# A change to a kernel

A Trainium2 kernel in raw Bass. Each change is traced through the code before it is run; then its result is given, and at the end why.

## The inputs

From the reference program:

~~~python
kernel_name = 'mk_decoder_preln_d2_seqx_r4_7eca59'
~~~

The reference program's inputs, by name, type and shape:

~~~text
x: float32 [2, 1024, 256]
ctx_768: float32 [2, 154, 192]
L0_attn_Wqkv: float32 [16, 256, 48]
L0_attn_bqkv: float32 [16, 48]
L0_attn_Wout: float32 [256, 256]
L0_attn_bout: float32 [256]
L0_xattn_Wq: float32 [256, 1024]
L0_xattn_Wk: float32 [192, 1024]
L0_xattn_Wv: float32 [192, 1024]
L0_xattn_Wo: float32 [1024, 256]
L0_xattn_bo: float32 [256]
L0_ffn_w_shared_in: float32 [256, 512]
L0_ffn_w_shared_out: float32 [256, 256]
L0_ffn_w1_shared: float32 [256, 512]
L0_ffn_w2: float32 [8, 256, 256]
L0_ffn_w_gate: float32 [256, 8]
L0_ffn_gate_bias: float32 [8]
L1_attn_w_i: float32 [256, 256]
L1_attn_w_f: float32 [256, 256]
L1_attn_w_g: float32 [256, 256]
L1_attn_w_o: float32 [256, 256]
L1_attn_nw_i: float32 [256]
L1_attn_nw_f: float32 [256]
L1_attn_nw_g: float32 [256]
L1_attn_nw_o: float32 [256]
L1_attn_g_norm_w: float32 [256]
L1_xattn_Wq: float32 [256, 256]
L1_xattn_bq: float32 [256]
L1_xattn_Wk: float32 [192, 256]
L1_xattn_bk: float32 [256]
L1_xattn_Wv: float32 [192, 256]
L1_xattn_bv: float32 [256]
L1_xattn_Wo: float32 [256, 256]
L1_xattn_bo: float32 [256]
L1_ffn_W_in: float32 [256, 256]
L1_ffn_b_in: float32 [256]
L1_ffn_W_gate: float32 [256, 8]
L1_ffn_b_gate: float32 [8]
L1_ffn_W1: float32 [8, 256, 1024]
L1_ffn_b1: float32 [8, 1024]
L1_ffn_W2: float32 [8, 1024, 256]
L1_ffn_b2: float32 [8, 256]
L1_ffn_W_out: float32 [256, 256]
L1_ffn_b_out: float32 [256]
~~~

## The kernel

This version passes the check below. Parts that the changes do not touch are left out, as marked.

~~~python
from contextlib import ExitStack
import concourse.bass as bass
from concourse import mybir
ALU = mybir.AluOpType
ACT = mybir.ActivationFunctionType
AX = mybir.AxisListType
F32 = mybir.dt.float32
F32R = mybir.dt.float32r
BF16 = mybir.dt.bfloat16
U32 = mybir.dt.uint32
P = 128
B = 2
# ... lines 13 to 15 left out
NT = N // P
# ... lines 17 to 19 left out
DH = D // H
M = 154
# ... lines 22 to 25 left out
VW = 32
HPU = 4
# ... lines 28 to 31 left out
def raw(ap):
    return ap.bitcast(F32) if ap.dtype == F32R else ap
class Signal:
    def __init__(self, sem):
        self.sem = sem
        self.base = 0
    def at(self, n):
        return self.base + n
# ... lines 40 to 43 left out
        self.sem, self.base, self.n = signal.sem, signal.base, 0
# ... lines 45 to 47 left out
class Core:
# ... lines 49 to 58 left out
        self.ps = ctx.enter_context(nc.psum_tensor("ps", [P, 8, 512], F32))
        self.rowstat = Measure(self, ctx)
    def sb(self, ctx, name, shape, dt):
        self.named[name] = self.named.get(name, 0) + 1
        if self.named[name] > 1:
            name = f"{name}_{self.named[name]}"
        return ctx.enter_context(self.nc.sbuf_tensor(name, shape, dt))
    def sig(self, name):
        if name not in self.signals:
            k = len(self.signals)
            if k == len(self.semaphores):
                self.semaphores.append(Signal(self.ctx.enter_context(self.nc.semaphore(f"signal{k}"))))
            self.signals[name] = self.semaphores[k]
        return self.signals[name]
# ... lines 73 to 136 left out
            dve.wait_ge(self.s["turned"].sem, self.s["turned"].at(2 * g + 2))
# ... lines 138 to 145 left out
            act.wait_ge(self.s["turned"].sem, self.s["turned"].at(2 * g + 1))
# ... lines 147 to 157 left out
                last.then_inc(self.s["turned"].sem, 1)
# ... lines 159 to 161 left out
    def done(self, turned=True):
# ... lines 163 to 165 left out
def front(c, ct, v_all, scr_q, scr_k, attention):
    nc, ps = c.nc, c.ps
    wqkv, bqkv = c.arg["L0_attn_Wqkv"], c.arg["L0_attn_bqkv"]
    G = NT // 4
    with ExitStack() as ctx:
        def sb(name, shape, dt=F32):
            return c.sb(ctx, "fr_" + name, shape, dt)
# ... lines 173 to 183 left out
        measured, averaged, eps_in, rooted, inverted, shifted, normal, turned, c_turned, c_set, xt_act, xt_dve = (
            c.sig("fr_" + k) for k in ("measured", "averaged", "eps_in", "rooted", "inverted", "shifted", "normal",
                                       "turned", "c_turned", "c_set", "xt_act", "xt_dve"))
        mm, s_full, s_high, s_rest, s_mid, s_low, v_set = (
            c.sig("fr_" + k) for k in ("mm", "full", "high", "rest", "mid", "low", "v_set"))
        sent = attention.sent
        blocks = [(i, m) for m in range(KD) for i in range(2)]
        NC = N // 512
        steps = [(m, g) for m in range(len(blocks)) for g in range(NC)]
        NS = len(steps)
# ... lines 194 to 407 left out
class SelfAttention:
# ... lines 409 to 417 left out
        def sb(name, shape, dt=F32):
            return c.sb(ctx, "sa_" + name, shape, dt)
# ... lines 420 to 423 left out
    def stage(self, sp, u):
        b, g = UNITS[u]
        slot, done = u % self.SLOTS, self.staged[u % self.SLOTS]
        rows = slice(HPU * DH * g, HPU * DH * (g + 1))
# ... lines 428 to 437 left out
        for sb in range(HBLK * SUBS[k][1], HBLK * SUBS[k][1] + HBLK):
# ... lines 439 to 452 left out
    def order(self):
# ... lines 454 to 464 left out
        area, bank = [0.0] * self.AREAS, [0.0] * self.EXPS
        uses = exped = 0
        parts, rows, step_end, copied, weighed = {}, {}, {}, {}, []
# ... lines 468 to 534 left out
    def run(self):
        c, ps, o_tok = self.c, self.c.ps, self.o_tok
        with ExitStack() as ctx:
            def sb(name, shape, dt=F32):
                return c.sb(ctx, "sa_" + name, shape, dt)
# ... lines 540 to 546 left out
            filled, freed, s_chain, s_parts, scored, exped, weighed, copied, inverted, joined, selected = (
# ... lines 548 to 567 left out
            with c.nc.Block() as block:
# ... lines 569 to 624 left out
                def _(pe):
# ... lines 626 to 668 left out
                    def weigh(k, kb):
                        b, g = UNITS[SUBS[k][0]]
                        if kb == 0 and k:
                            pe.wait_ge(copied.sem, copied.at(k))
# ... lines 673 to 682 left out
                    def out(k, _):
                        to = take(use["out", k, 0])
                        pe.wait_ge(copied.sem, copied.at(k + 1))
# ... lines 686 to 700 left out
                def _(act):
# ... lines 702 to 710 left out
                    def copy_out(k):
# ... lines 712 to 714 left out
                        act.activation(o_raw[:, k % 2, :], ps[:, self.OUT_BANK, :], ACT.Copy).then_inc(copied.sem, 1)
# ... lines 716 to 763 left out
            for x, n in ([(filled, total), (freed, total), (s_chain, self.chained), (s_parts, NSUB), (scored, chunk0[-1]),
                          (exped, chunk0[-1]), (weighed, step0[-1]), (copied, NSUB), (inverted, NSUB), (joined, len(UNITS)), (selected, HBLK * NSUB)]
                         + [(x, 16 * PARTS * len(range(i, NSUB, self.NEGS))) for i, x in enumerate(rows_in)]):
# ... lines 767 to 790 left out
def project_out(c, ct, weights, cross):
    nc, ps = c.nc, c.ps
    o_tok, out_w, wk, wv, wq, wo = weights.o_tok, weights.out_w, weights.wk, weights.wv, weights.wq, weights.wo
    W, HB, MB, OB = cross.width, cross.hb, cross.blocks, cross.outs
    KB, cols = B * M, 512
    ln = cross.ln
    vjobs = [(b, n0) for b in range(B) for n0 in range(0, H * W, cols)]
    NV = len(vjobs)
    with ExitStack() as ctx:
        ot = c.sb(ctx, "po_ot", [P, 2, KD * P], F32)
# ... lines 801 to 808 stand in the diff
            def _(sp):
                sp.dma_start(cross.bb[:, :], c.arg["L0_xattn_bo"].rearrange("(a b) -> a b", a=1).partition_broadcast(P)
                             ).then_inc(bo_in.sem, 16)
                sp.wait_ge(bo_in.sem, bo_in.at(16))
            @block.gpsimd
            def _(pool):
                pool.wait_ge(weights.out_in.sem, weights.out_in.at(32))
# ... lines 816 to 823 stand in the diff
                    pool.wait_ge(q_low.sem, q_low.at(2 * k + 1))
                    pool.tensor_tensor(cross.wql[:, k, :], wq[:, k, :], raw(cross.wqh[:, k, :]), ALU.subtract
                                       ).then_inc(q_low.sem, 1)
                for i in range(2):
                    a = slice(OB // 2 * i, OB // 2 * i + OB // 2)
                    pool.wait_ge(o_high.sem, o_high.at(i + 1))
                    pool.tensor_tensor(cross.wol[:, a, :], wo[:, a, :], raw(cross.woh[:, a, :]), ALU.subtract
                                       ).then_inc(o_low.sem, 1)
            @block.tensor
            def _(pe):
                def turn(t):
                    if t >= 2:
                        pe.wait_ge(copied.sem, copied.at(t - 1))
# ... lines 837 to 843 left out
                for t in range(NT):
                    if t + 1 < NT:
                        turn(t + 1)
                    pe.wait_ge(copied.sem, copied.at(t + 1))
                    if t >= 2:
                        pe.wait_ge(added.sem, added.at(t - 1))
# ... lines 850 to 852 left out
                    last.then_inc(mm.sem, 1)
                pe.wait_ge(weights.kv_in.sem, weights.kv_in.at(64))
                for u, (b, n0) in enumerate(vjobs):
                    if u >= 2:
                        pe.wait_ge(added.sem, added.at(NT - 3 + u))
# ... lines 858 to 860 left out
                    last.then_inc(vmm.sem, 1)
                for m in range(MB):
                    if m >= 4:
                        pe.wait_ge(k_low.sem, k_low.at(m - 3))
                    for k in range(2):
                        last = pe.matmul(ps[:, m % 4, 0:KB], wk[:, k, P * m:P * m + P], ct[:, k, :],
                                         start=(k == 0), stop=(k == 1))
                    last.then_inc(kmm.sem, 1)
                    if m in (1, 3):
                        b = m // 2
                        pe.wait_ge(v_set.sem, v_set.at(b + 1))
                        for j in range(4):
                            for k in range(2):
                                last = pe.matmul(ps[VW * j:VW * j + REST, bank(b), 0:QUADS * W],
                                                 ct[:, k, M * b + MAIN:M * b + M],
                                                 wv[:, k, :].rearrange("p (g j e) -> p j g e", j=4, e=W)[:, j, :, :],
                                                 start=(k == 0), stop=(k == 1))
                        last.then_inc(vmm.sem, 1)
            @block.scalar
            def _(act):
                def split(i):
                    if i < KD:
                        if i == 0:
                            act.wait_ge(weights.q_in.sem, weights.q_in.at(16 * KD))
                        act.activation(cross.wqh[:, i, :], wq[:, i, :], ACT.Copy, scale=W ** -0.5).then_inc(q_high.sem, 1)
                    else:
                        a = slice(OB // 2 * (i - KD), OB // 2 * (i - KD) + OB // 2)
                        if i == KD:
                            act.wait_ge(weights.o_in.sem, weights.o_in.at(16))
                        act.activation(cross.woh[:, a, :], wo[:, a, :], ACT.Copy).then_inc(o_high.sem, 1)
                for t in range(NT):
                    act.wait_ge(turned.sem, turned.at(t + 1))
                    if t >= 2:
                        act.wait_ge(mm.sem, mm.at(t - 1))
                    act.activation(ot[:, t % 2, :], ps[:, 2 * (t % 2), 0:KD * P], ACT.Copy).then_inc(copied.sem, 1)
                    if t in (3, 6, 9, 12):
                        split(t // 3 - 1)
                for u, (b, n0) in enumerate(vjobs):
                    act.wait_ge(vmm.sem, vmm.at(u + 1))
                    h0, hn = n0 // W, cols // W
# ... lines 901 to 913 stand in the diff
                for t in range(NT):
                    dve.wait_ge(mm.sem, mm.at(t + 1))
                    dve.wait_ge(biased.sem, biased.at(t + 1))
                    dve.tensor_tensor(c.x[:, t, :], ps[:, 4 + t % 2, 0:D], c.x[:, t, :], ALU.add).then_inc(added.sem, 1)
                    if t:
                        c.rowstat.tile(dve, t - 1, added, t)
# ... lines 920 to 934 stand in the diff
                            dve.wait_ge(r_zero.sem, r_zero.at(1))
                        dve.wait_ge(vmm.sem, vmm.at(NV + b + 1))
                        for j in range(4):
                            rows = slice(VW * j, VW * j + REST)
                            src = ps[rows, 4 + (b + 2) % 4, 0:QUADS * W].rearrange("p (g e) -> p g e", g=QUADS)
                            dve.tensor_copy(cross.vr[rows, b, :, j, 0:W], src).then_inc(r_set.sem, 1)
# ... lines 941 to 947 stand in the diff
E8 = 8
class Route:
    def __init__(self, c, ctx, name, normalized, weight):
        self.c, self.normalized, self.weight = c, normalized, weight
        self.bias = c.sb(ctx, name + "_bias", [P, E8], F32)
        self.logits = c.sb(ctx, name + "_logits", [P, NT, E8], F32)
# ... lines 954 to 959 left out
        self.filled, self.shifted, self.exped, self.chain, self.weighted = (
            c.sig(k) for k in ("rt_logits", "rt_shifted", "rt_exp", "rt_chain", "rt_weighted"))
        self.bank = 7
# ... lines 963 to 971 left out
    def vector(self, dve):
        def rows(a):
# ... lines 974 to 976 left out
        ps = self.c.ps[:, self.bank, 0:NT * E8].rearrange("p (t e) -> p t e", e=E8)
# ... lines 978 to 983 left out
        dve.tensor_tensor(self.logits[:, :, :], self.logits[:, :, :], rows(top), ALU.subtract).then_inc(self.shifted.sem, 1)
# ... lines 985 to 990 left out
        dve.tensor_tensor(probs[:, :, :], self.exps[:, :, :], rows(inverse), ALU.mult).then_inc(link.sem, 1)
# ... lines 992 to 1003 left out
        for j in range(2):
            dve.tensor_tensor(self.pick[:, j, :, :], iota, rows(self.index_f[:, :, j]), ALU.is_equal).then_inc(link.sem, 1)
# ... lines 1006 to 1023 left out
def ffn_shared(c):
    nc, ps = c.nc, c.ps
    NC, HB = N // 512, D // P
    with ExitStack() as ctx:
# ... lines 1028 to 1039 left out
        pair, s_silu, s_full, s_high, s_low, out, added = (
# ... lines 1041 to 1045 left out
        with nc.Block() as block:
# ... lines 1047 to 1059 left out
            def _(pe):
# ... lines 1061 to 1075 left out
                def outputs(g):
# ... lines 1077 to 1081 left out
                    for t in range(4):
                        cols = slice(P * t, P * t + P)
                        for q in range(OUTS):
                            n = OUTS * (4 * g + t) + q
                            if n >= 4:
                                pe.wait_ge(added.sem, added.at(n - 3))
# ... lines 1088 to 1101 left out
            def _(act):
# ... lines 1103 to 1106 left out
                for k in range(HB):
                    act.activation(w2_high[:, k, :], w2[:, k, :], ACT.Copy).then_inc(w2_h.sem, 1)
                def high(n):
# ... lines 1110 to 1113 left out
                    act.activation(hid[:, g % 2, net, m, 0, :], full[:, n % 2, :], ACT.Copy).then_inc(s_high.sem, 1)
# ... lines 1115 to 1124 left out
            def _(dve):
# ... lines 1126 to 1129 left out
                def low(n):
                    g, net, m = pairs[n]
                    dve.wait_ge(s_high.sem, s_high.at(n + 1))
                    dve.tensor_tensor(hid[:, g % 2, net, m, 1, :], full[:, n % 2, :],
                                                hid[:, g % 2, net, m, 0, :].bitcast(F32), ALU.subtract).then_inc(s_low.sem, 1)
# ... lines 1135 to 1183 left out
def recurrent(c):
    nc, ps = c.nc, c.ps
# ... lines 1186 to 1191 left out
    with ExitStack() as ctx:
        def sb(name, shape, dt=F32):
            return c.sb(ctx, "hg_" + name, shape, dt)
# ... lines 1195 to 1220 left out
        def at(eng, name, n):
            eng.wait_ge(s[name].sem, s[name].at(n))
        def back_out(t):
            return ps[:, BACK, 0:D]
        with nc.Block() as block:
# ... lines 1226 to 1289 left out
                    last.then_inc(s["turned"].sem, 1)
# ... lines 1291 to 1429 left out
            def _(dve):
# ... lines 1431 to 1439 left out
                def rows(t):
# ... lines 1441 to 1542 left out
                                                 ALU.mult, ALU.add).then_inc(s["added"].sem, 1)
                        if o:
                            c.rowstat.tile(dve, o - 1, s["added"], o)
                        if o == NT - 1:
                            c.rowstat.tile(dve, o, s["added"], NT)
# ... lines 1548 to 1559 left out
HB = DM // P
# ... lines 1561 to 1583 left out
        def sb(name, shape, dt=F32):
            return c.sb(ctx, "mp_" + name, shape, dt)
# ... lines 1586 to 1593 left out
        self.ones, self.before = sb("ones", [P, P]), sb("before", [P, P])
        self.rev, self.tile = sb("rev", [P, E8]), sb("tile", [P, TILES])
        self.top, self.rank = sb("top", [P, TK, NT]), sb("rank", [P, TK, NT])
        self.same = work[:, 0:NT * E8].rearrange("p (t e) -> p t e", e=E8)
# ... lines 1598 to 1601 left out
        self.base, self.count, self.tiles, self.end, self.first = (
            sb(k, [P, E8]) for k in ("base", "count", "tiles", "end", "first"))
# ... lines 1604 to 1612 left out
        self.found, self.value, self.pad = sb("found", [P, 2, SLOTS]), sb("value", [P, SLOTS]), sb("pad", [P, SLOTS])
# ... lines 1614 to 1670 left out
        c, ps = self.c, self.c.ps
# ... lines 1672 to 1680 left out
                last.then_inc(self.s["turned"].sem, 1)
# ... lines 1682 to 1729 left out
        c, ps = self.c, self.c.ps
# ... lines 1731 to 1747 left out
            act.wait_ge(self.s["turned"].sem, self.s["turned"].at(2 * g + k + 1))
# ... lines 1749 to 1751 left out
        c, ps = self.c, self.c.ps
# ... lines 1753 to 1881 left out
def moe_experts(c, tokens, results, b1_cols, share, w_out, b_out):
    nc, ps = c.nc, c.ps
    TURN, MID, OUT = (0, 7), 1, 5
    with ExitStack() as ctx:
# ... lines 1886 to 1889 left out
        row = c.sb(ctx, "me_row", [P, 2, SUB, D], F32)
# ... lines 1891 to 1900 left out
        turned, h_high, h_low, w_high, w_low, mm, s_full, high, low, out, added, biased = (c.sig(k) for k in (
# ... lines 1902 to 1910 left out
        with nc.Block() as block:
# ... lines 1912 to 2057 left out
            def _(dve):
# ... lines 2059 to 2080 left out
                for u in range(TILES):
                    for b in range(HB):
# ... lines 2083 to 2085 left out
                        dve.tensor_tensor(mid[:, u % 2, b, 1, :], full[:, n % 4, :], raw(mid[:, u % 2, b, 0, :]),
                                          ALU.subtract).then_inc(low.sem, 1)
# ... lines 2088 to 2103 left out
def moe_collect(c, results, share, w_out):
    nc, ps = c.nc, c.ps
    with ExitStack() as ctx:
# ... lines 2107 to 2110 left out
        weighed, summed, turned, copied, mm, added = (c.sig(k) for k in (
# ... lines 2112 to 2118 left out
        with nc.Block() as block:
# ... lines 2120 to 2123 left out
            def _(pe):
                def turn(t):
                    pe.wait_ge(summed.sem, summed.at(t + 1))
                    if t >= 2:
                        pe.wait_ge(copied.sem, copied.at(t - 1))
# ... lines 2129 to 2133 left out
                for t in range(NT):
                    if t + 1 < NT:
                        turn(t + 1)
                    pe.wait_ge(copied.sem, copied.at(t + 1))
                    if t >= 2:
                        pe.wait_ge(added.sem, added.at(t - 1))
# ... lines 2140 to 2142 left out
                    last.then_inc(mm.sem, 1)
            @block.scalar
            def _(act):
# ... lines 2146 to 2154 left out
                for t in range(NT):
                    act.wait_ge(turned.sem, turned.at(t + 1))
                    if t >= 2:
                        act.wait_ge(mm.sem, mm.at(t - 1))
                    act.activation(ot[:, t % 2, :], ps[:, t % 2, 0:KD * P], ACT.Copy).then_inc(copied.sem, 1)
# ... lines 2160 to 2162 left out
            def _(dve):
                def finish(t):
                    dve.wait_ge(mm.sem, mm.at(t + 1))
                    dve.tensor_tensor(c.x[:, t, :], ps[:, 4 + t % 2, 0:D], c.x[:, t, :], ALU.add
                                      ).then_inc(added.sem, 1)
# ... lines 2168 to 2210 left out
def self_and_wide_cross(c, ct, scratch):
    with ExitStack() as ctx:
# ... lines 2213 to 2221 left out
        cross = Cross(c, ctx, 0, True, ct)
# ... lines 2223 to 2245 left out
REST = M - MAIN
QUADS = H // 4
PAIR = 2
NPAIR = NT // PAIR
class Cross:
    def __init__(self, c, ctx, layer, wide, ct):
        self.c, self.ctx, self.layer, self.wide, self.ct = c, ctx, layer, wide, ct
        self.width = 64 if wide else DH
        self.vw = 64 if wide else VW
        self.hb = P // self.width
        self.blocks = H // self.hb
        self.ho = P // self.vw
        self.outs = H // self.ho
        self.biased = not wide
        per = (2,) if wide else (3, 3, 2)
        self.groups = [(m, self.hb * m + sum(per[:i]), n) for m in range(self.blocks) for i, n in enumerate(per)]
        self.ns = len(self.groups)
        self.quad_after = [max(i for i, (_, h, _n) in enumerate(self.groups) if h <= 4 * q + 3) + 1 for q in range(QUADS)]
        self.rounds = self.outs // 4
        name = f"cx{layer}_"
        self.name = name
        sb = lambda n, shape, dt=F32: c.sb(ctx, name + n, shape, dt)
# ... lines 2268 to 2275 stand in the diff
        self.wol = sb("wol", [P, self.outs, D], F32R)
        self.bb = sb("bb", [P, D])
        self.bq = sb("bq", [P, self.blocks])
    def arg(self, k):
        return self.c.arg[f"L{self.layer}_xattn_{k}"]
    def run(self, room):
        c, ps, ctx = self.c, self.c.ps, self.ctx
        W, HB, MB, OB, NS, VWD, HO, RN = (self.width, self.hb, self.blocks, self.outs, self.ns, self.vw, self.ho,
                                          self.rounds)
        ln, wide, biased, groups, quad_after = self.ln, self.wide, self.biased, self.groups, self.quad_after
        c.rowstat.begin()
        S_BANK, T_BANK, Q_BANK, O_BANK, OUT_BANK_ = 0, 3, 5, 6, 7
        SR = 3
        TOK = PAIR * P
        sb = lambda n, shape, dt=F32: c.sb(ctx, self.name + n, shape, dt)
# ... lines 2291 to 2293 left out
        qh = sb("qh", [P, 2, MB, TOK], F32R)
        ql = sb("ql", [P, 2, MB, TOK], F32R)
        p = room[:, 0:H * M].rearrange("p (h m) -> p h m", h=H)
        pn = room[:, 2560:7680].rearrange("p (i n) -> p i n", i=2)
        pt = room[:, 7680:10240].rearrange("p (i n) -> p i n", i=5)
        oh = sb("oh", [P, OB * P], F32R)
        ol = sb("ol", [P, OB * P], F32R)
        top = sb("top", [P, 2, H])
        den = sb("den", [P, 2, H])
        rinv = sb("rinv", [P, 2, H])
        s_xn, s_x, s_xh, s_xl, s_q, s_qh, s_ql, s_s, s_top, s_exp, s_rinv, s_norm, s_t, s_ta, s_td, s_o, s_oh, s_ol, \
            s_out, s_add, s_biased, s_pad = (c.sig("cr_" + k) for k in (
                "xn", "x", "xh", "xl", "q", "qh", "ql", "s", "top", "exp", "rinv", "norm", "t", "ta", "td", "o", "oh",
                "ol", "out", "add", "biased", "pad"))
        TURNS = (0, 1, 4, 2, 3) if wide else (0, 1, 2, 3, 4)
        ON_ACT = (1, 3) if wide else (1,)
        ON_DVE = tuple(i for i in range(5) if i not in ON_ACT)
# ... lines 2311 to 2317 stand in the diff
                eng.wait_ge(s_ta.sem, s_ta.at(len(ON_ACT) * t + ON_ACT.index(i) + 1))
            else:
                eng.wait_ge(s_td.sem, s_td.at(len(ON_DVE) * t + ON_DVE.index(i) + 1))
        def due(table, t, s):
            return [(t - late, r) for at, late, r in table if at == s and 0 <= t - late < NT]
        def next_rounds(t):
            g, rounds = ((t + 3) // 2, range(0, QR // 2)) if t % 2 else ((t + 2) // 2, range(QR // 2, QR))
            return g, rounds if g < NPAIR else ()
        def round_at(t, s):
            g, rounds = next_rounds(t)
            return [(g, r) for i, r in enumerate(rounds) if s == Q_AT[i]]
        with c.nc.Block() as block:
            @block.gpsimd
            def _(pool):
                pool.memset(pn[:, :, 4 * 512:].rearrange("p s (h k) -> p s h k", k=VW)[:, :, :, REST:VW],
                            0.0).then_inc(s_pad.sem, 1)
                for t in range(NT):
                    pool.wait_ge(s_xn.sem, s_xn.at(t + 1))
                    pool.tensor_tensor(c.x[:, t, :], c.x[:, t, :], self.bb[:, :], ALU.add).then_inc(s_biased.sem, 1)
                    for q in range(QUADS):
# ... lines 2338 to 2343 left out
                        pool.tensor_tensor(
                            pn[:, t % 2, 2048 + P * q:2048 + P * q + P].rearrange("p (h k) -> p h k", h=4)[:, :, 0:REST],
                            p[:, 4 * q:4 * q + 4, MAIN:M], inv.to_broadcast([P, 4, REST]), ALU.mult).then_inc(s_norm.sem, 1)
            @block.tensor
            def _(pe):
                def turn_x(g):
                    pe.wait_ge(s_xn.sem, s_xn.at(PAIR * g + PAIR))
                    if g:
                        pe.wait_ge(s_ql.sem, s_ql.at(QR * g))
                    for k in range(KD):
                        for i in range(PAIR):
                            last = pe.transpose(ps[:, Q_BANK, TOK * k + P * i:TOK * k + P * i + P],
                                                xn[:, (PAIR * g + i) % 4, P * k:P * k + P], c.ident[:, :])
                    last.then_inc(s_x.sem, 1)
                def queries(g, r):
                    if r == 0:
                        pe.wait_ge(s_xl.sem, s_xl.at(g + 1))
                    else:
                        pe.wait_ge(s_ql.sem, s_ql.at(QR * g + r))
                    terms = [(k, w, v) for k in range(KD) for w, v in ((self.wqh, xh), (self.wqh, xl), (self.wql, xh))]
                    for j in range(2):
                        m = 2 * r + j
                        for i, (k, w, v) in enumerate(terms):
# ... lines 2367 to 2385 stand in the diff
                        wait_turned(pe, (n - 2) // 5, (n - 2) % 5)
                    pe.wait_ge(s_norm.sem, s_norm.at(4 * t + min(q, 3) + 1))
                    for j in range(4):
                        last = pe.transpose(ps[:, T_BANK + n % 2, P * j:P * j + P],
                                            pn[:, t % 2, 512 * q + P * j:512 * q + P * j + P], c.ident[:, :])
                    last.then_inc(s_t.sem, 1)
                def weigh(t, r):
                    n, b = RN * t + r, t // ST
                    if n:
                        pe.wait_ge(s_ol.sem, s_ol.at(n))
                    need = {0: (0, 1, 2), 1: (3, 4)}[r] if wide else range(5)
                    for i in need:
                        wait_turned(pe, t, i)
                    for u in range(4):
                        for j in range(HO):
                            h = HO * (4 * r + u) + j
                            q = TURNS.index(h // 4)
                            pe.matmul(ps[VWD * j:VWD * j + VWD, O_BANK, P * u:P * u + P], self.vm[:, b, h, :],
                                      pt[:, q, P * (h % 4):P * (h % 4) + P], start=(u == 0), stop=False,
                                      skip_group_check=True)
                    for u in range(4):
                        h = HO * (4 * r + u)
                        q, j = divmod(h, 4)
                        last = pe.matmul(ps[:, O_BANK, P * u:P * u + P], self.vr[:, b, q, j:j + HO, :],
                                         pt[:, TURNS.index(4), P * q:P * q + P], start=False, stop=(u == 3),
                                         skip_group_check=True)
                    last.then_inc(s_o.sem, 1)
                def output(t, r):
                    pe.wait_ge(s_ol.sem, s_ol.at(RN * t + r + 1))
                    if r == 0 and t:
                        pe.wait_ge(s_add.sem, s_add.at(t))
                    terms = [(u, a, w) for u in range(4 * r, 4 * r + 4)
                             for a, w in ((oh, self.woh), (ol, self.woh), (oh, self.wol))]
                    for i, (u, a, w) in enumerate(terms):
                        last = pe.matmul(ps[:, OUT_BANK_, 0:D], a[:, P * u:P * u + P], w[:, u, :],
                                         start=(r == 0 and i == 0), stop=(r == RN - 1 and i == len(terms) - 1))
                    last.then_inc(s_out.sem, 1)
# ... lines 2423 to 2434 stand in the diff
                            for u, r in due(V_AT, t, s):
                                weigh(u, r)
                        if 0 <= t < NT and s < 5:
                            turn(t, s)
                        for u, r in due(OUT_AT, t, s):
                            output(u, r)
                        if wide:
# ... lines 2442 to 2444 left out
            def _(act):
                def high_x(g):
                    act.wait_ge(s_x.sem, s_x.at(g + 1))
                    act.activation(xh[:, g % 2, :, :].rearrange("p k r -> p (k r)"), ps[:, Q_BANK, :],
                                   ACT.Copy).then_inc(s_xh.sem, 1)
                def high_q(g, r):
                    act.wait_ge(s_q.sem, s_q.at(QR * g + r + 1))
                    if r == 0 and g >= 2:
                        act.wait_ge(s_s.sem, s_s.at(NS * PAIR * (g - 1)))
                    if biased:
                        for j in range(2):
                            m = 2 * r + j
                            last = act.activation(qh[:, g % 2, m, :], ps[:, Q_BANK, TOK * j:TOK * j + TOK],
                                                  ACT.Identity, bias=self.bq[:, m:m + 1])
                    else:
                        last = act.activation(qh[:, g % 2, 2 * r:2 * r + 2, :].rearrange("p m r -> p (m r)"),
                                              ps[:, Q_BANK, :], ACT.Copy)
                    last.then_inc(s_qh.sem, 1)
                def exp(t, s):
                    n = NS * t + s
                    _, h, hn = groups[s]
                    act.wait_ge(s_top.sem, s_top.at(n + 1))
                    if t:
                        act.wait_ge(s_norm.sem, s_norm.at(4 * (t - 1) + (h + hn - 1) // 4 + 1))
# ... lines 2469 to 2471 left out
                    last.then_inc(s_exp.sem, 1)
                def turned(t, i):
                    act.wait_ge(s_t.sem, s_t.at(5 * t + i + 1))
                    act.activation(pt[:, i, :], ps[:, T_BANK + (5 * t + i) % 2, :], ACT.Copy).then_inc(s_ta.sem, 1)
                def high_o(t, r):
                    act.wait_ge(s_o.sem, s_o.at(RN * t + r + 1))
                    act.activation(oh[:, 512 * r:512 * r + 512], ps[:, O_BANK, :], ACT.Copy).then_inc(s_oh.sem, 1)
# ... lines 2479 to 2498 left out
            def _(dve):
                def normal(t):
                    if t >= 4:
                        dve.wait_ge(s_x.sem, s_x.at((t - 4) // PAIR + 1))
                    dve.tensor_scalar(xn[:, t % 4, :], c.x[:, t, :], ln.mv[:, t, 0:1], ln.rstd[:, t:t + 1],
                                      ALU.subtract, ALU.mult).then_inc(s_xn.sem, 1)
                def low_x(g):
                    dve.wait_ge(s_xh.sem, s_xh.at(g + 1))
                    dve.tensor_tensor(xl[:, g % 2, :, :].rearrange("p k r -> p (k r)"), ps[:, Q_BANK, :],
                                      raw(xh[:, g % 2, :, :]).rearrange("p k r -> p (k r)"), ALU.subtract).then_inc(s_xl.sem, 1)
                def low_q(g, r):
                    dve.wait_ge(s_qh.sem, s_qh.at(QR * g + r + 1))
# ... lines 2511 to 2521 left out
                    last.then_inc(s_ql.sem, 1)
                def highest(t, s):
                    n = NS * t + s
                    _, h, hn = groups[s]
                    dve.wait_ge(s_s.sem, s_s.at(n + 1))
# ... lines 2527 to 2529 left out
                def inverse(t, q):
                    dve.wait_ge(s_exp.sem, s_exp.at(NS * t + quad_after[q]))
# ... lines 2532 to 2537 left out
                def low_o(t, r):
                    dve.wait_ge(s_oh.sem, s_oh.at(RN * t + r + 1))
                    dve.tensor_tensor(ol[:, 512 * r:512 * r + 512], ps[:, O_BANK, :], raw(oh[:, 512 * r:512 * r + 512]),
                                      ALU.subtract).then_inc(s_ol.sem, 1)
                def add(t):
                    dve.wait_ge(s_out.sem, s_out.at(RN * t + RN))
                    dve.wait_ge(s_biased.sem, s_biased.at(t + 1))
                    dve.tensor_tensor(c.x[:, t, :], ps[:, OUT_BANK_, 0:D], c.x[:, t, :], ALU.add).then_inc(s_add.sem, 1)
# ... lines 2546 to 2552 left out
                for r in range(QR):
# ... lines 2554 to 2557 left out
                for t in range(-1, NT + 1):
                    if t % 2 and (t + 3) // 2 < NPAIR:
                        low_x((t + 3) // 2)
                    for s in range(NS):
# ... lines 2562 to 2567 left out
                        if not wide:
# ... lines 2569 to 2576 left out
                        for q in range(QUADS):
                            if t + 1 < NT and quad_after[q] == s:
                                inverse(t + 1, q)
                        if wide:
                            for u, r in due(V_AT, t, s):
                                low_o(u, r)
        c.rowstat.done()
        for s, n in ((s_xn, NT), (s_x, NPAIR), (s_xh, NPAIR), (s_xl, NPAIR), (s_q, QR * NPAIR), (s_qh, QR * NPAIR),
                     (s_ql, QR * NPAIR), (s_s, NS * NT), (s_top, NS * NT), (s_exp, NS * NT), (s_rinv, 4 * NT),
                     (s_norm, 4 * NT), (s_t, 5 * NT), (s_ta, len(ON_ACT) * NT), (s_td, len(ON_DVE) * NT), (s_o, RN * NT),
                     (s_oh, RN * NT), (s_ol, RN * NT), (s_out, RN * NT), (s_add, NT), (s_biased, NT), (s_pad, 1)):
            s.passed(n)
class CrossNarrow:
    def __init__(self, c, ctx, layer, ct):
        self.c, self.ctx, self.layer, self.ct = c, ctx, layer, ct
        self.name = f"cn{layer}_"
        self.ln = Moments(c, ctx, self.name + "ln")
    def arg(self, k):
        return self.c.arg[f"L{self.layer}_xattn_{k}"]
    def run(self):
        c, ps, ct, ln = self.c, self.c.ps, self.ct, self.ln
        c.rowstat.begin()
        sb = lambda n, shape, dt=F32: c.sb(self.ctx, self.name + n, shape, dt)
        KB = B * M
        HP = H // 2
        TOK = PAIR * P
        S_BANK, SR, T_BANK, Q_BANK, O_BANK, OUT_BANK_ = 0, 3, 3, 5, 6, 7
        groups = [(8 * m + a, n) for m in range(2) for a, n in ((0, 3), (3, 3), (6, 2))]
        NS = len(groups)
# ... lines 2606 to 2613 left out
        kth, ktl = sb("kth", [P, B, KD, M], F32R), sb("ktl", [P, B, KD, M], F32R)
        kd = sb("kd", [96, B, HP, 2, M], F32R)
        vm, vr = sb("vm", [P, B, H, VW]), sb("vr", [P, B, QUADS, 4, VW])
        xn = sb("xn", [P, 4, D])
        xh, xl = sb("xh", [P, KD, TOK], F32R), sb("xl", [P, KD, TOK], F32R)
        qh, ql = sb("qh", [P, 2, KD, TOK], F32R), sb("ql", [P, 2, KD, TOK], F32R)
# ... lines 2620 to 2625 left out
        on = sb("on", [P, D])
        oh, ol = sb("oh", [P, KD, P], F32R), sb("ol", [P, KD, P], F32R)
        k_in, v_in, q_in, o_in, zeroed, kmm, k_high, k_low, k_set, vmm, v_set, bset, q_high, q_low, o_high, o_low = (
            c.sig("cn_" + k) for k in ("k_in", "v_in", "q_in", "o_in", "zeroed", "kmm", "k_high", "k_low", "k_set", "vmm",
                                       "v_set", "bset", "q_high", "q_low", "o_high", "o_low"))
        s_xn, s_x, s_xh, s_xl, s_q, s_qh, s_ql, s_qd, s_s, s_top, s_exp, s_t, s_ta, s_td, s_o, s_raw, s_back, s_rinv, \
            s_on, s_again, s_oh, s_ol, s_out, s_add, s_biased = (c.sig("cn_s_" + k) for k in (
# ... lines 2633 to 2638 left out
        def ahead(t):
# ... lines 2640 to 2646 left out
        with c.nc.Block() as block:
            @block.sync
            def _(sp):
# ... lines 2650 to 2662 left out
                sp.wait_ge(k_high.sem, k_high.at(KD))
# ... lines 2664 to 2671 left out
                sp.wait_ge(k_low.sem, k_low.at(KD))
# ... lines 2673 to 2679 left out
                for g in range(NPAIR):
                    if g >= 2:
                        sp.wait_ge(s_s.sem, s_s.at(NS * PAIR * (g - 1)))
                    sp.wait_ge(s_qh.sem, s_qh.at(g + 1))
                    for i in (0, 2):
                        for u in range(4):
                            sp.dma_start(raw(qd[32 * i:32 * i + 32, g % 2, :, :]).rearrange("r (m g) n -> r g m n", g=4)[:, u, :, :],
                                         raw(qh[32 * u:32 * u + 32, g % 2, :, :])).then_inc(s_qd.sem, 16)
                    sp.wait_ge(s_ql.sem, s_ql.at(g + 1))
                    for u in range(4):
                        sp.dma_start(raw(qd[32:64, g % 2, :, :]).rearrange("r (m g) n -> r g m n", g=4)[:, u, :, :],
                                     raw(ql[32 * u:32 * u + 32, g % 2, :, :])).then_inc(s_qd.sem, 16)
            @block.gpsimd
            def _(pool):
# ... lines 2694 to 2696 left out
                pool.memset(p[:, :, :, M:160], 0.0).then_inc(zeroed.sem, 1)
# ... lines 2698 to 2704 left out
                for t in range(NT):
                    pool.wait_ge(s_xn.sem, s_xn.at(t + 1))
                    pool.tensor_tensor(c.x[:, t, :], c.x[:, t, :], bb[:, :], ALU.add).then_inc(s_biased.sem, 1)
            @block.tensor
            def _(pe):
                def turn_x(g):
                    pe.wait_ge(s_xn.sem, s_xn.at(PAIR * g + PAIR))
                    if g:
                        pe.wait_ge(s_ql.sem, s_ql.at(g))
# ... lines 2714 to 2718 left out
                def queries(g):
                    pe.wait_ge(s_xl.sem, s_xl.at(g + 1))
                    if g == 0:
                        pe.wait_ge(q_low.sem, q_low.at(1))
# ... lines 2723 to 2728 left out
                def scores(t, s):
                    n = NS * t + s
                    h, hn = groups[s]
                    b, g, i = t // ST, t // PAIR, t % PAIR
                    if n == 0:
                        pe.wait_ge(k_set.sem, k_set.at(16 * 24))
                        pe.wait_ge(v_set.sem, v_set.at(NV))
                    if s == 0 and i == 0:
                        pe.wait_ge(s_qd.sem, s_qd.at(16 * NCOPY * (g + 1)))
                    if n >= SR:
                        pe.wait_ge(s_exp.sem, s_exp.at(n - SR + 1))
                    while hn:
                        a = min(2 - h % 2, hn)
                        at = M * (h - groups[s][0])
                        last = pe.matmul(ps[:, S_BANK + n % SR, at:at + M * a], qd[:, g % 2, h // 2, P * i:P * i + P],
                                         kd[:, b, h // 2, h % 2:h % 2 + a, :], start=(at == 0), stop=(hn == a),
                                         skip_group_check=True)
                        h, hn = h + a, hn - a
                    last.then_inc(s_s.sem, 1)
                def turn(t, i):
# ... lines 2749 to 2751 left out
                    pe.wait_ge(s_exp.sem, s_exp.at(NS * t + need[min(i, 3)]))
# ... lines 2753 to 2764 left out
                def weigh(t):
                    b = t // ST
                    if t:
                        pe.wait_ge(s_ol.sem, s_ol.at(t))
# ... lines 2769 to 2842 left out
            def _(act):
# ... lines 2844 to 2856 left out
                def exp(t, s):
                    n = NS * t + s
                    h, hn = groups[s]
# ... lines 2860 to 2919 left out
            def _(dve):
# ... lines 2921 to 2935 left out
                def highest(t, s):
                    n = NS * t + s
                    h, hn = groups[s]
# ... lines 2939 to 2989 left out
                for b in range(B):
                    for j in range(4):
                        rows = slice(VW * j, VW * j + REST)
# ... lines 2993 to 3095 left out
~~~

## The check

Each version is built for the chip and then run in the instruction-level simulator with its race detector on. The run must end, and the outputs must be finite and agree with the reference within bounds. A version can fail by a data race, a semaphore race, a deadlock, NaN or inf, wrong values, a read of memory that it has not written, or a refusal by the build. The simulator fills memory that was never written with NaN and refuses most reads of bytes that still belong to an earlier tile.

## Change 1, to the kernel above

~~~diff
--- before.py
+++ after.py
@@ -801,8 +801,8 @@
         c.rowstat.begin()
         bo_in, turned, copied, mm, added, biased = (c.sig("po_" + k) for k in ("bo_in", "turned", "copied", "mm", "added",
                                                                                "biased"))
-        r_zero, k_zero, kmm, k_high, k_low, vmm, v_set, r_set, q_high, q_low, o_high, o_low = (
-            c.sig("cp_" + k) for k in ("r_zero", "k_zero", "kmm", "k_high", "k_low", "vmm", "v_set", "r_set", "q_high",
+        r_zero, kmm, k_high, k_low, vmm, v_set, r_set, q_high, q_low, o_high, o_low = (
+            c.sig("cp_" + k) for k in ("r_zero", "kmm", "k_high", "k_low", "vmm", "v_set", "r_set", "q_high",
                                        "q_low", "o_high", "o_low"))
         with nc.Block() as block:
             @block.sync
@@ -816,8 +816,6 @@
                 for t in range(NT):
                     pool.tensor_tensor(c.x[:, t, :], c.x[:, t, :], weights.out_b, ALU.add).then_inc(biased.sem, 1)
                 pool.memset(cross.vr[:, :, :, :, :], 0.0).then_inc(r_zero.sem, 1)
-                pool.memset(cross.kh[:, :, :, :, :].bitcast(F32), 0.0).then_inc(k_zero.sem, 1)
-                pool.memset(cross.kl[:, :, :, :, :].bitcast(F32), 0.0).then_inc(k_zero.sem, 1)
                 for k in range(KD):
                     pool.wait_ge(q_high.sem, q_high.at(k + 1))
                     pool.tensor_scalar(wq[:, k, :], wq[:, k, :], W ** -0.5, None, ALU.mult).then_inc(q_low.sem, 1)
@@ -901,13 +899,10 @@
                     act.activation(cross.vm[:, b, h0:h0 + hn, 0:W],
                                    ps[:, 4 + (u + 2) % 4, 0:cols].rearrange("p (h e) -> p h e", h=hn), ACT.Copy
                                    ).then_inc(v_set.sem, 1)
-                act.wait_ge(k_zero.sem, k_zero.at(1))
                 for m in range(MB):
                     act.wait_ge(kmm.sem, kmm.at(m + 1))
-                    for j in range(HB):
-                        last = act.activation(cross.kh[W * j:W * j + W, :, m, j, :],
-                                              ps[W * j:W * j + W, m % 4, 0:KB].rearrange("p (b k) -> p b k", b=B), ACT.Copy)
-                    last.then_inc(k_high.sem, 1)
+                    act.activation(cross.kh[:, :, m, :], ps[:, m % 4, 0:KB].rearrange("p (b k) -> p b k", b=B), ACT.Copy
+                                   ).then_inc(k_high.sem, 1)
                 ln.scalar(act)
             @block.vector
             def _(dve):
@@ -920,15 +915,10 @@
                 c.rowstat.tile(dve, NT - 1, added, NT)
                 dve.wait_ge(c.rowstat.averaged.sem, c.rowstat.averaged.at(NT))
                 ln.vector(dve)
-                dve.wait_ge(k_zero.sem, k_zero.at(2))
                 for m in range(MB):
                     dve.wait_ge(k_high.sem, k_high.at(m + 1))
-                    for j in range(HB):
-                        rows = slice(W * j, W * j + W)
-                        last = dve.tensor_tensor(cross.kl[rows, :, m, j, :],
-                                                 ps[rows, m % 4, 0:KB].rearrange("p (b k) -> p b k", b=B),
-                                                 raw(cross.kh[rows, :, m, j, :]), ALU.subtract)
-                    last.then_inc(k_low.sem, 1)
+                    dve.tensor_tensor(cross.kl[:, :, m, :], ps[:, m % 4, 0:KB].rearrange("p (b k) -> p b k", b=B),
+                                      raw(cross.kh[:, :, m, :]), ALU.subtract).then_inc(k_low.sem, 1)
                     if m in (2, 4):
                         b = m // 2 - 1
                         if b == 0:
@@ -941,7 +931,7 @@
                 ln.vector_end(dve)
         ln.done()
         c.rowstat.done()
-        for s, k in ((bo_in, 16), (turned, NT), (copied, NT), (mm, NT), (added, NT), (biased, NT), (r_zero, 1), (k_zero, 2),
+        for s, k in ((bo_in, 16), (turned, NT), (copied, NT), (mm, NT), (added, NT), (biased, NT), (r_zero, 1),
                      (kmm, MB), (k_high, MB), (k_low, MB), (vmm, NV + B), (v_set, NV), (r_set, 4 * B), (q_high, KD),
                      (q_low, 2 * KD), (o_high, 2), (o_low, 2)):
             s.passed(k)
@@ -2268,8 +2258,8 @@
         self.ln = Moments(c, ctx, name + "ln")
         self.wqh = sb("wqh", [P, KD, H * self.width], F32R)
         self.wql = sb("wql", [P, KD, H * self.width], F32R)
-        self.kh = sb("kh", [P, B, self.blocks, self.hb, M], F32R)
-        self.kl = sb("kl", [P, B, self.blocks, self.hb, M], F32R)
+        self.kh = sb("kh", [P, B, self.blocks, M], F32R)
+        self.kl = sb("kl", [P, B, self.blocks, M], F32R)
         self.vm = sb("vm", [P, B, H, self.vw])
         self.vr = sb("vr", [P, B, QUADS, 4, self.vw])
         self.woh = sb("woh", [P, self.outs, D], F32R)
@@ -2311,7 +2301,7 @@
         V_AT = ((4, 0, 0), (7, 0, 1)) if wide else ((0, 1, 0),)
         OUT_AT = ((2, 1, 1), (6, 0, 0)) if wide else ((3, 1, 0),)
         ADD_AT = 3 if wide else 4
-        Q_AT = (2, 6) if wide else (3,)
+        Q_AT = (2, 5) if wide else (3,)
         QR = MB // 2
         def wait_turned(eng, t, i):
             if i in ON_ACT:
@@ -2367,19 +2357,28 @@
                             last = pe.matmul(ps[:, Q_BANK, TOK * j:TOK * j + TOK], w[:, k, P * m:P * m + P],
                                              v[:, g % 2, k, :], start=(i == 0), stop=(i == len(terms) - 1))
                     last.then_inc(s_q.sem, 1)
-                def scores(t, s):
-                    n = NS * t + s
-                    m, h, hn = groups[s]
+                def half_score(n, j, k):
+                    t, m = divmod(n, NS)
                     b, g, i = t // ST, t // PAIR, t % PAIR
-                    if s == 0 and i == 0:
-                        pe.wait_ge(s_ql.sem, s_ql.at(QR * g + QR))
-                    if n >= SR:
-                        pe.wait_ge(s_exp.sem, s_exp.at(n - SR + 1))
-                    j = h - HB * m
-                    for k, (a, v) in enumerate(((qh, self.kh), (ql, self.kh), (qh, self.kl))):
-                        last = pe.matmul(ps[:, S_BANK + n % SR, 0:M * hn], a[:, g % 2, m, P * i:P * i + P],
-                                         v[:, b, m, j:j + hn, :], start=(k == 0), stop=(k == 2))
-                    last.then_inc(s_s.sem, 1)
+                    rows = slice(W * j, W * j + W)
+                    a, v = ((qh, self.kh), (ql, self.kh), (qh, self.kl))[k]
+                    return pe.matmul(ps[:, S_BANK + n % SR, M * j:M * j + M], a[rows, g % 2, m, P * i:P * i + P],
+                                     v[rows, b, m, :], start=(j == 0 and k == 0), stop=(j == 1 and k == 2),
+                                     skip_group_check=True)
+                def scores(n):
+                    ahead = n + 1
+                    if ahead < NS * NT:
+                        if ahead % (NS * PAIR) == 0:
+                            pe.wait_ge(s_ql.sem, s_ql.at(QR * (ahead // (NS * PAIR)) + QR))
+                        if ahead >= SR:
+                            pe.wait_ge(s_exp.sem, s_exp.at(ahead - SR + 1))
+                    for k in range(3):
+                        if ahead < NS * NT:
+                            half_score(ahead, 0, k)
+                        if n >= 0:
+                            last = half_score(n, 1, k)
+                    if n >= 0:
+                        last.then_inc(s_s.sem, 1)
                 def turn(t, i):
                     n, q = 5 * t + i, TURNS[i]
                     if n >= 2:
@@ -2423,12 +2422,13 @@
                 turn_x(0)
                 for r in range(QR):
                     queries(0, r)
+                scores(-1)
                 for t in range(-1, NT + 1):
                     if t % 2 and (t + 3) // 2 < NPAIR:
                         turn_x((t + 3) // 2)
                     for s in range(NS):
                         if t + 1 < NT:
-                            scores(t + 1, s)
+                            scores(NS * (t + 1) + s)
                         for g, r in round_at(t, s):
                             queries(g, r)
                         if not wide:
~~~

### Trace

1. The hunks, in order.
 - `project_out` signal list: `k_zero` is dropped from both the tuple and the name list.
 - Pool: the two memsets of `cross.kh` and `cross.kl` go, with their `k_zero` increments.
 - ACT: the `k_zero` wait goes. The per-head loop becomes one `activation` into `cross.kh[:, :, m, :]`, reading bank m%4 and incrementing `k_high`.
 - DVE: the `k_zero` wait goes. One `tensor_tensor` writes `cross.kl[:, :, m, :]` and increments `k_low`.
 - `passed` list: `(k_zero, 2)` goes.
 - `Cross`: `kh` and `kl` lose the `hb` axis.
 - `Q_AT` for wide becomes (2, 5).
 - PE: `scores(t, s)` becomes `half_score(n, j, k)` plus `scores(n)`, on banks 0 to 2 with `s_ql`, `s_exp` and `s_s`.
 - PE loop: `scores(-1)` is added and calls become `scores(NS * (t + 1) + s)`.

2. Sizes. `for q in range(QUADS)` on pool goes with `s_norm` passed at 4*NT, so QUADS is 4 and H is 16. Wide gives W = 64, hb = 2, blocks = 8, `per = (2,)`, so NS = 8 = MB and QR = 4. The group at s is (s, 2s, 2). `divmod(n, NS)` therefore gives the token tile and the block m.

3. Signals. The new tuple holds r_zero, kmm, k_high, k_low, vmm, v_set, r_set, q_high, q_low, o_high and o_low: eleven targets against eleven names. `passed` lists the same ones. `k_high` and `k_low` each still rise once per m, matching (k_high, MB) and (k_low, MB). No printed wait on `k_zero` survives.

4. Did a removed `k_zero` wait also order something else? DVE's `k_zero` wait of 2 followed the `vr` memset in pool order, and the first `tensor_copy` into `cross.vr` needs that memset. It has its own line, `dve.wait_ge(r_zero.sem, r_zero.at(1))`, at b == 0. ACT needed the wait only before writing `kh`, which pool no longer touches. That is closed.

5. Are the unzeroed bytes of `kh` ever read? For each m the ACT write covers all 128 partitions, both b and all 154 keys; m runs 0..7, so the tensor is full. `kl` likewise. Shapes: `ps[:, m % 4, 0:KB]` with KB = 308 becomes [P, 2, 154], equal to `kh[:, :, m, :]`. The DVE subtract has one PSUM input and one SBUF input, which the engine allows. Bank reuse still goes through `k_low.at(m - 3)`.

6. Is the mathematics unchanged? Formerly block (m, j) of `kh` held head 2m+j on rows 64j..64j+63 and zeros elsewhere, contracted over 128 rows. Now rows 64j..64j+63 of `qh` and `kh` are contracted alone. The same products are summed. The three terms (qh·kh, ql·kh, qh·kl) are kept. Output columns `M*j:M*j+M` are 0..153 and 154..307, where the old call put j = 0 and 1. The readers see the same layout.

7. Accumulation bits. In bank n%3, `half_score(n, 0, 0)` alone has start. By the Trainium skill's PSUM page it clears the bits of the whole 2 KiB bank on all written quadrants (here all four). Then j=0, k=1,2 add in columns 0..153. `half_score(n, 1, 0)` with start False meets clear bits in 154..307 and overwrites, and k=1,2 add. No second start touches that bank until n+3. The groups use disjoint columns, the idiom the page accepts.

8. Do two row tiles write one bank at once? The j=0 halves use rows 0–63 and the j=1 halves rows 64–127, so they may run concurrently, and the PSUM page calls different row tiles in one bank at the same time an error. Sequence for scores(4): (5,0,0), (4,1,0), (5,0,1), (4,1,1), (5,0,2), (4,1,2), on banks 2,1,2,1,2,1. Then scores(5): (6,0,0) bank 0, (5,1,0) bank 2.
 The neighbours (4,1,2) bank 1 and (6,0,0) bank 0 differ. The closest same-bank pair across tiles is (5,0,2) and (5,1,0). Between them stand (4,1,2), which occupies the same rows as (5,1,0), and (6,0,0), which occupies the same rows as (5,0,2). Since the tensor page says matmuls start and end in program order, (5,1,0) starts no earlier than (6,0,0), which must itself follow (5,0,2) through rows 0–63. The interleave keeps them apart.

9. The edges of that sequence. scores(-1) issues (0,0,0..2) on bank 0; then `turn_x(1)` puts full-height transposes in, then (1,0,0) on bank 1 and (0,1,0) on bank 0. At the last n, `ahead < NS * NT` fails and only (n,1,0..2) run; between (n,0,2) and (n,1,0) still stands (n-1,1,2), on the same rows as (n,1,0). Other PE work (queries in bank 5, turns in 3 and 4, weigh in 6, output in 7) avoids banks 0–2.

10. Bank reuse against readers. Before writing `ahead`, PE waits `s_exp.at(ahead - SR + 1)`, so exp of ahead-3 has finished. For ahead=3 that is 1, exp of n=0. `exp` waits `s_top.at(n + 1)`, so `highest` is done too. The j=1 half of n goes to a bank whose wait was taken one call earlier. While DVE and ACT read bank n%3 after `s_s` n+1, scores(n+1) writes (n+2)%3 and (n+1)%3 only. The increment sits on (n,1,2), the last writer of bank n, and matmuls complete in order.

11. Does the earlier exp wait deadlock? scores(n) now needs exp of n-2 instead of n-3. Exp n-2 needs top n-2, which needs `s_s` n-1, given by scores(n-2), already issued. scores(2) waits for exp 0, which needs scores(0). At a tile boundary, scores(8(t+1)) needs exp 8t+6, whose norm wait concerns tile t-1. The full ACT and DVE slot orders are left out. With two slots of slack, only work in those slots depending on later PE slots could close a cycle; none is printed.

12. Does the earlier `s_ql` wait deadlock? For pair g, the wait moves to n = 16g-1, i.e. loop t = 2g-2 at s = 7, with count 4g+4. At even t, `next_rounds` gives g=(t+2)//2 and rounds 2 and 3, now placed at slots 2 and 5. Round 3 is issued two slots before the wait, and its `s_ql` needs high_q and low_q. With the old 6 a follower one slot late would land at slot 7 behind `highest`, which itself needs scores at slot 7; at 5 it lands at 6, needing only scores already issued. For g=0, scores(-1) waits 4, after four `queries(0, r)`, and the DVE prelude has `for r in range(QR)`. The exact slot of low_q is in left-out lines.

13. Is `qh` overwritten early? `high_q(g, 0)` waits `s_s.at(16*(g-1))`, fired by half (16(g-1)-1, 1, 2), the last read of pair g-2. The early half of the next pair reads the other slot, behind `s_ql`. That closes.

14. Operand legality. K = 64 rows starting at 0 or 64 are row-tile positions the tensor page admits, and both operands start on the same partition. N = 154 fits a bank; column offset 616 bytes is aligned to 4 bytes. Dtypes are still the float32r pair.

15. Weighing. No fault was found. The riskiest new access is (n,1,0) entering a bank just written by the other row tile, closed by the alternating `half_score(ahead, 0, k)` and `half_score(n, 1, k)`. What remains is a cycle through the unprinted ACT/DVE slot order, which the move `Q_AT = (2, 5)` appears to answer. The forecast is that it passes.

Verdict before the run: it passes the check (chance of passing: 82 in 100).

### Result

The version failed with a data race.

~~~text
PsumBankConflict: PSUM bank conflict (core 0): PE WRITE(ps) and the earlier PE WRITE(ps) both use PSUM bank 0, partitions 0-31, and nothing orders them: the earlier instruction is PE instruction #1751 and engine PE is only synchronized with PE instructions through #1748. PSUM collision: two Tensor Engine matmuls from different row tiles (stationary operands at SBUF partitions 0 and 64, tiling mode 64x128) write the same PSUM bank quadrant (partitions 0-127 and 0-127) without ordering. The PE array runs different row tiles of one tiling mode concurrently; on trn2 this is NRT error 1004 (PSUM_COLLISION) at 4 or more fp32 columns per matmul and silently wrong sums at 1-2 columns.
Prior Instruction I-5686 :  PE Matmult out=[dt.float32@ps_set:[[4096, 128], [1, 154]]] in=[dt.float32r@cx0_kl_set:[[2464, 64], [1, 154]], dt.float32r@cx0_qh_set:[[4096, 64], [1, 128]]] start_tensor_calc=False stop_tensor_calc=False tile_size=(64, 128) tile_position=(0, 0) 
Current Instruction I-5694 :  PE Matmult out=[dt.float32@ps_set+154:[[4096, 128], [1, 154]]] in=[dt.float32r@cx0_kh_set+157696:[[2464, 64], [1, 154]], dt.float32r@cx0_qh_set+262144:[[4096, 64], [1, 128]]] start_tensor_calc=False stop_tensor_calc=False tile_size=(64, 128) tile_position=(64, 0) 
~~~

## Trying a fix

The message names two PE writes to bank 0. #1751 is `half_score(0, 0, 2)`: `cx0_kl` and `cx0_qh` at offset 0, output column 0, tile (0, 0). The later one is `half_score(0, 1, 0)`: offsets 157696 = 64*2464 and 262144 = 64*4096, column 154, tile (64, 0). `scores(-1)` issues the first, `scores(0)` the second. Only waits count as order here, and they reach #1748, likely the last query matmul through `s_ql`. Later `scores(n)` waits for exp n-2, which also does not cover `half_score(n, 0, 2)`. The split into `rows` halves set this off; step 8 took issue order for ordering. A repair needs a completion count on each first half, awaited before the second. `s_s` alone has none for n = 0, so a new signal serves every n and keeps the interleave.

~~~diff
--- before.py
+++ after.py
@@ -2293,7 +2293,7 @@
         rinv = sb("rinv", [P, 2, H])
         s_xn, s_x, s_xh, s_xl, s_q, s_qh, s_ql, s_s, s_top, s_exp, s_rinv, s_norm, s_t, s_ta, s_td, s_o, s_oh, s_ol, \
-            s_out, s_add, s_biased, s_pad = (c.sig("cr_" + k) for k in (
+            s_out, s_add, s_biased, s_pad, s_half = (c.sig("cr_" + k) for k in (
                 "xn", "x", "xh", "xl", "q", "qh", "ql", "s", "top", "exp", "rinv", "norm", "t", "ta", "td", "o", "oh",
-                "ol", "out", "add", "biased", "pad"))
+                "ol", "out", "add", "biased", "pad", "half"))
         TURNS = (0, 1, 4, 2, 3) if wide else (0, 1, 2, 3, 4)
         ON_ACT = (1, 3) if wide else (1,)
@@ -2375,6 +2375,10 @@
                     for k in range(3):
                         if ahead < NS * NT:
-                            half_score(ahead, 0, k)
+                            first = half_score(ahead, 0, k)
+                            if k == 2:
+                                first.then_inc(s_half.sem, 1)
                         if n >= 0:
+                            if k == 0:
+                                pe.wait_ge(s_half.sem, s_half.at(n + 1))
                             last = half_score(n, 1, k)
                     if n >= 0:
@@ -2585,5 +2589,6 @@
                      (s_ql, QR * NPAIR), (s_s, NS * NT), (s_top, NS * NT), (s_exp, NS * NT), (s_rinv, 4 * NT),
                      (s_norm, 4 * NT), (s_t, 5 * NT), (s_ta, len(ON_ACT) * NT), (s_td, len(ON_DVE) * NT), (s_o, RN * NT),
-                     (s_oh, RN * NT), (s_ol, RN * NT), (s_out, RN * NT), (s_add, NT), (s_biased, NT), (s_pad, 1)):
+                     (s_oh, RN * NT), (s_ol, RN * NT), (s_out, RN * NT), (s_add, NT), (s_biased, NT), (s_pad, 1),
+                     (s_half, NS * NT)):
             s.passed(n)
 class CrossNarrow:
~~~

The wait for n + 1 covers `half_score(n, 0, 2)`, issued one call earlier, so it cannot deadlock, and the next increment follows the wait. `s_exp` already orders the second half of n before the first half of n + 3. The signal rises NS * NT times, which `passed` records. Risks are one more semaphore and a fault hidden behind the first, above all a cycle in the unprinted ACT and DVE slots. A pass is likely. Chance of passing: 86 in 100.

The patched version passed the check.

The run confirms that a completion count on `half_score(ahead, 0, 2)`, awaited before `half_score(n, 1, 0)`, supplies the missing order, and that no further fault shows in the check; the patched version was not run on a chip. The patch cures the fault. It gives up any overlap between the end of the first half and the start of the second half of the same n. It keeps the pairing with `half_score(ahead, 0, k)`. A count of its own for each first half is not the only repair: from n = 1 on, `s_s.at(n)` rises with `half_score(n - 1, 1, 2)`, which follows `half_score(n, 0, 2)` in PE order, so a wait for it would cover that write too, and only n = 0 would need another count.

## Why change 1 failed

The Trainium skill's PSUM page gives the rule: different row tiles may not access one bank at the same time, and software must synchronize them. Before the change each score matmul spanned all 128 rows, so one bank never had two row tiles and queue order was enough. The collision is real on trn2, but whether this pair, with a matmul and transposes between, would overlap on a chip was not run.

The trace in hindsight. Step 8 asked the right question and closed it wrongly: "The interleave keeps them apart". It assumed that a matmul occupying the same rows in between means that the earlier write to PSUM has finished. The tensor page gives program order of starts and ends, but also says that one matmul's drain overlaps the next one's fill, and that different row tiles start about 4 ns apart. So `half_score(6, 0, 0)` may enter while `half_score(5, 0, 2)` drains, with `half_score(5, 1, 0)` close behind. Spacing is not synchronization.

Step 9 even wrote down the failing pair, "(1,0,0) on bank 1 and (0,1,0) on bank 0" after (0,0,0..2), and saw no need for more than the transposes in between; for the last n it relied on (n-1,1,2) in the same way. Step 15 named the right access as the riskiest and again took the alternation as closing it. Listing the waits in `scores` would have shown it: for n = 0, `ahead` is 1, so neither inner `if` adds a wait. Step 10 is sound: reuse of a bank after three score groups is held by `s_exp`.

To carry over. When matmuls of different row tiles of one tiling mode write the same quadrant of one PSUM bank, look for an explicit drain of PE between them, or for a semaphore wait before the later one that shows the earlier one complete, through its own count or that of a later PE matmul; matmuls merely issued in between do not count as that order.
